# Reordering the drain of a software-pipelined attention and FFN kernel: last-step statistics, last-chunk FFN halves and output normalisation across four engines

A Trainium2 kernel in raw Bass, reviewed for correctness before it was run.

## The reference

~~~python
import numpy as np
import jax
import jax.numpy as jnp
def _softmax(x, axis=-1):
    return jax.nn.softmax(x, axis=axis)
def _gelu(x):
    return jax.nn.gelu(x, approximate=True)
def _silu(x):
    return jax.nn.silu(x)
def _sigmoid(x):
    return jax.nn.sigmoid(x)
def _layernorm(x, axis=-1, eps=1e-05):
    m = jnp.mean(x, axis=axis, keepdims=True)
    v = jnp.var(x, axis=axis, keepdims=True)
    return (x - m) / jnp.sqrt(v + eps)
def _scatter_add(tgt, idx, src, axis=0):
    return tgt.at[idx].add(src)
def _segment_sum(src, seg, n):
    return jax.ops.segment_sum(src, seg, n)
kernel_name = 'mk_seq_postln_d1_jaxref_r8_f4a712'
def setup_inputs(seed: int=0):
    np.random.seed(seed)
    _w = jnp.asarray
    def _L0_attn_setup():
        import jax, jax.numpy as jnp
        import numpy as np
        B, T, DM = (2, 256, 128)
        DH = 128
        NH = DM // DH
        ROTARY_BASE = 10000.0
        def fractional_rope(x, base):
            dh = x.shape[-1]
            rot, skip = jnp.split(x, 2, axis=-1)
            width = rot.shape[-1]
            half = width // 2
            t = rot.shape[-2]
            positions = jnp.arange(t)[:, None]
            dims = jnp.arange(half)
            ang_freqs = jnp.power(base, -dims / half)[None, :]
            radians = positions * ang_freqs
            cos = jnp.cos(radians).astype(x.dtype)
            sin = jnp.sin(radians).astype(x.dtype)
            even, odd = jnp.split(rot, 2, axis=-1)
            r_even = even * cos - odd * sin
            r_odd = even * sin + odd * cos
            return jnp.concatenate([r_even, r_odd, skip], axis=-1)
        key = jax.random.key(seed)
        ks = jax.random.split(key, 5)
        scale = (1.0 / DM) ** 0.5
        x = jax.random.normal(ks[0], (B, T, DM), dtype=jnp.float32)
        wq = jax.random.normal(ks[1], (NH, DM, DH), dtype=jnp.float32) * scale
        wk = jax.random.normal(ks[2], (NH, DM, DH), dtype=jnp.float32) * scale
        wv = jax.random.normal(ks[3], (NH, DM, DH), dtype=jnp.float32) * scale
        wo = jax.random.normal(ks[4], (NH * DH, DM), dtype=jnp.float32) * (1.0 / (NH * DH)) ** 0.5
        return {'x': x, 'wq': wq, 'wk': wk, 'wv': wv, 'wo': wo}
    _L0_attn_in = _L0_attn_setup()
    def _L0_ffn_setup():
        import jax, jax.numpy as jnp
        import numpy as np
        def _binarize(w):
            alpha = jax.lax.stop_gradient(jnp.mean(jnp.abs(w), axis=1, keepdims=True))
            bw = alpha * jnp.sign(w)
            return w + jax.lax.stop_gradient(bw - w)
        key = jax.random.key(seed)
        k1, k2, k3, k4, k5 = jax.random.split(key, 5)
        D, H = (128, 512)
        x = jax.random.normal(k1, (64, 196, D), dtype=jnp.float32)
        w1 = jax.random.normal(k2, (H, D), dtype=jnp.float32) * 0.02
        b1 = jax.random.normal(k3, (H,), dtype=jnp.float32) * 0.02
        w2 = jax.random.normal(k4, (D, H), dtype=jnp.float32) * 0.02
        b2 = jax.random.normal(k5, (D,), dtype=jnp.float32) * 0.02
        return {'x': x, 'w1': w1, 'b1': b1, 'w2': w2, 'b2': b2}
    _L0_ffn_in = _L0_ffn_setup()
    _d = {'L0_attn_x': _L0_attn_in['x'], 'L0_attn_wq': _L0_attn_in['wq'], 'L0_attn_wk': _L0_attn_in['wk'], 'L0_attn_wv': _L0_attn_in['wv'], 'L0_attn_wo': _L0_attn_in['wo'], 'L0_ffn_w1': _L0_ffn_in['w1'], 'L0_ffn_b1': _L0_ffn_in['b1'], 'L0_ffn_w2': _L0_ffn_in['w2'], 'L0_ffn_b2': _L0_ffn_in['b2']}
    _x0 = _d['L0_attn_x']
    _d['L0_attn_x'] = jax.random.normal(jax.random.fold_in(jax.random.key(seed), 1), (8, 1024, 128), dtype=_x0.dtype)
    del _x0
    return _d
def reference(L0_attn_x, L0_attn_wq, L0_attn_wk, L0_attn_wv, L0_attn_wo, L0_ffn_w1, L0_ffn_b1, L0_ffn_w2, L0_ffn_b2):
    def _L0_attn_ref(x, wq, wk, wv, wo):
        import jax, jax.numpy as jnp
        import numpy as np
        B, T, DM = (2, 256, 128)
        DH = 128
        NH = DM // DH
        ROTARY_BASE = 10000.0
        def fractional_rope(x, base):
            dh = x.shape[-1]
            rot, skip = jnp.split(x, 2, axis=-1)
            width = rot.shape[-1]
            half = width // 2
            t = rot.shape[-2]
            positions = jnp.arange(t)[:, None]
            dims = jnp.arange(half)
            ang_freqs = jnp.power(base, -dims / half)[None, :]
            radians = positions * ang_freqs
            cos = jnp.cos(radians).astype(x.dtype)
            sin = jnp.sin(radians).astype(x.dtype)
            even, odd = jnp.split(rot, 2, axis=-1)
            r_even = even * cos - odd * sin
            r_odd = even * sin + odd * cos
            return jnp.concatenate([r_even, r_odd, skip], axis=-1)
        b, t, dm = x.shape
        q = jnp.einsum('btd,hdk->bhtk', x, wq)
        k = jnp.einsum('btd,hdk->bhtk', x, wk)
        v = jnp.einsum('btd,hdk->bhtk', x, wv)
        q = fractional_rope(q, ROTARY_BASE)
        k = fractional_rope(k, ROTARY_BASE)
        inv_sqrt_dh = DH ** (-0.5)
        q = q * inv_sqrt_dh
        k = k * inv_sqrt_dh
        s = jnp.einsum('bhik,bhjk->bhij', q, k)
        i = jnp.arange(t)[:, None]
        j = jnp.arange(t)[None, :]
        mask = jnp.less(i, j).astype(s.dtype)
        s = s - 1e+30 * mask
        p = jax.nn.softmax(s, axis=-1)
        o = jnp.einsum('bhij,bhjv->bihv', p, v)
        o = jnp.reshape(o, (b, t, NH * DH))
        return jnp.einsum('bto,od->btd', o, wo)
    def _L0_ffn_ref(x, w1, b1, w2, b2):
        import jax, jax.numpy as jnp
        import numpy as np
        def _binarize(w):
            alpha = jax.lax.stop_gradient(jnp.mean(jnp.abs(w), axis=1, keepdims=True))
            bw = alpha * jnp.sign(w)
            return w + jax.lax.stop_gradient(bw - w)
        bw1 = _binarize(w1)
        h = jnp.einsum('bsd,hd->bsh', x, bw1) + b1
        h = jax.nn.gelu(h, approximate=False)
        bw2 = _binarize(w2)
        out = jnp.einsum('bsh,dh->bsd', h, bw2) + b2
        return out
    x = L0_attn_x
    x = _layernorm(x + _L0_attn_ref(x, L0_attn_wq, L0_attn_wk, L0_attn_wv, L0_attn_wo), axis=-1)
    x = _layernorm(x + _L0_ffn_ref(x, L0_ffn_w1, L0_ffn_b1, L0_ffn_w2, L0_ffn_b2), axis=-1)
    return x
_drawn_inputs = setup_inputs
def setup_inputs(seed=0):
    import zlib
    import numpy as np
    out = dict(_drawn_inputs(seed))
    spreads = {}
    factors = {'L0_attn_wq': 6.157, 'L0_attn_wk': 6.087, 'L0_ffn_b1': 8.0, 'L0_ffn_b2': 2.786}
    for name, (base, spread) in spreads.items():
        noise = np.random.default_rng([zlib.crc32(name.encode()), seed]).standard_normal(out[name].shape)
        drawn = base * np.exp(spread * noise) if base else spread * noise
        out[name] = jnp.asarray(drawn.astype(out[name].dtype))
    for name, factor in factors.items():
        out[name] = (out[name] * factor).astype(out[name].dtype)
    return out
~~~

## The kernel before

This version passed the check below.

Parts that the change does not touch are left out, as marked.

~~~python
import numpy as np
import concourse.bass as bass
from concourse import mybir
from contextlib import ExitStack
F32 = mybir.dt.float32
F32R = mybir.dt.float32r
BF16 = mybir.dt.bfloat16
ALU = mybir.AluOpType
ACT = mybir.ActivationFunctionType
AX = mybir.AxisListType
LN_EPS = 1e-5
MASKED = -1e30
def attention_ffn_kernel(nc, x, wq, wk, wv, wo, w1, b1, w2, b2, cos_t, sin_t, out):
    B, T, D = x.shape
    H = w1.shape[0]
    P = 128
    NT = T // P
    NF = H // P
    BANK = 512
    TG = BANK // P
    NG = NT // TG
    ROT = D // 2
    HALF = ROT // 2
    ROW = [P * (r * (r + 1) // 2) for r in range(NT + 1)]
    KEYS = [TG * (g + 1) for g in range(NG)]
    NPT = sum(KEYS)
    ACT_PT = NPT - 4
    DVE_PT = NPT - ACT_PT
    LN_STEPS = 9
    FACTOR_STEPS = 7
    MEAN, VAR, RSTD = 2, 7, 8
    ctx = ExitStack()
    with ctx:
        def sb(name, shape, dt=F32):
            return ctx.enter_context(nc.sbuf_tensor(name, shape, dt))
        def sem(name):
            return ctx.enter_context(nc.semaphore(name))
# ... lines 38 to 96 left out
        wide = [ctx.enter_context(nc.psum_tensor(f"wide{i}", [P, 2 * BANK], F32)) for i in range(2)]
        turn = [ctx.enter_context(nc.psum_tensor(f"turn{i}", [P, BANK], F32)) for i in range(2)]
        acc = [ctx.enter_context(nc.psum_tensor(f"acc{i}", [P, BANK], F32)) for i in range(2)]
# ... lines 100 to 124 left out
        def halves(h):
            return slice(h * BANK, (h + 1) * BANK)
        def tiles(h):
            return range(TG * h, TG * (h + 1))
        x1_last = xq
# ... lines 130 to 136 left out
        def _(sp):
# ... lines 138 to 148 left out
            def step(b):
# ... lines 150 to 153 left out
                if has_a:
                    if not (isinstance(b, int) and b == 0):
                        sp.wait_ge(s_res1, at(NT, (b, 0), 0))
                    sp.dma_start(xa[:, :, :], x[b].rearrange("(n p) d -> p n d", p=P)).then_inc(s_xa_in, 16)
                if has_z:
                    sp.wait_ge(s_y, at(1, (b, -3), 1))
                    sp.dma_start(out[b - 3].rearrange("(n p) d -> p n d", p=P), y_out[:, :, :]).then_inc(s_stored, 16)
            run_steps(sp, step)
            for c in (z5, z6):
                sp.wait_ge(s_y, at(1, c, 1))
                sp.dma_start(out[c[0]].rearrange("(n p) d -> p n d", p=P), y_out[:, :, :]).then_inc(s_stored, 16)
            for h in range(NG):
                sp.wait_ge(s_y, at(1, z7, h + 1))
                sp.dma_start(out[B - 1][halves(h), :].rearrange("(n p) d -> p n d", p=P),
                             y_out[:, TG * h:TG * (h + 1), :]).then_inc(s_stored, 16)
            sp.wait_ge(s_stored, 16 * (B - 1 + NG))
        @block.gpsimd
        def _(pool):
            pool.memset(ident[:, :], 0.0).then_inc(s_const, 1)
            pool.memset(ident_bf[:, :], 0.0).then_inc(s_const, 1)
            pool.memset(mask_bf[:, :], 0.0).then_inc(s_const, 1)
            for c, value in ((minus_half[:, :], -0.5), (halves_c[:, :, :], 0.5), (inv_d_c[:, :], 1.0 / D),
                             (eps_c[:, :], LN_EPS)):
                pool.memset(c, value).then_inc(s_const, 1)
            pool.wait_ge(s_const, 7)
            for m in (ident, ident_bf):
                pool.affine_select(out=m[:, :], in_=m[:, :], compare_op=ALU.not_equal, fill=1.0,
                                   base=0, pattern=[[-1, P]], channel_multiplier=1).then_inc(s_const, 1)
            pool.affine_select(out=mask_bf[:, :], in_=mask_bf[:, :], compare_op=ALU.is_ge, fill=MASKED,
                               base=0, pattern=[[-1, P]], channel_multiplier=1).then_inc(s_const, 1)
            def norm_factors(stat, ln, done, c):
                def after(n):
                    pool.wait_ge(done, at(LN_STEPS, c, n))
                mean_e, m2_e, mean_o, m2_o = (stat[:, :, j] for j in (1, 2, 4, 5))
                total, diff, mean, half, m2, part, half2, var, rstd = (ln[:, j, :] for j in range(LN_STEPS))
                pool.tensor_tensor(total, mean_e, mean_o, ALU.add).then_inc(done, 1)
                pool.tensor_tensor(diff, mean_e, mean_o, ALU.subtract).then_inc(done, 1)
                pool.tensor_tensor(m2, m2_e, m2_o, ALU.add).then_inc(done, 1)
                after(2)
                pool.tensor_tensor(ln[:, 2:4, :], ln[:, 0:2, :], halves_c[:, :, :], ALU.mult).then_inc(done, 1)
                after(3)
                pool.tensor_tensor(part, m2, inv_d_c[:, :], ALU.mult).then_inc(done, 1)
                after(4)
                pool.tensor_tensor(half2, half, half, ALU.mult).then_inc(done, 1)
                after(6)
                pool.tensor_tensor(var, part, half2, ALU.add).then_inc(done, 1)
                after(7)
                pool.tensor_tensor(var, var, eps_c[:, :], ALU.add).then_inc(done, 1)
                after(8)
                pool.tensor_tensor(rstd, var, minus_half[:, :], ALU.pow).then_inc(done, 1)
            def step(b):
                has_q, has_a, has_f, has_o, has_z = stages(b)
                q, f, z = (b, 1), (b, -1), (b, -3)
                if has_z:
                    pool.wait_ge(s_stat2, at(1, z, 1))
                    norm_factors(stat2, ln2, s_ln2, z)
                if has_f:
                    pool.wait_ge(s_stat1, at(1, f, 1))
                    norm_factors(stat1, ln1, s_ln1, f)
                if isinstance(b, int) and b == B - 1:
                    pool.wait_ge(s_stat2, at(1, z5, 1))
                    norm_factors(stat2, ln2, s_ln2, z5)
                if has_q:
                    for h in range(NG):
                        rows = slice(2 * TG * h, 2 * TG * (h + 1))
                        pool.wait_ge(s_rot_mul, at(NG, q, h + 1))
                        pool.tensor_tensor(qk_tok[:, rows, 0:ROT], rot_cos[:, rows, :], rot_sin[:, rows, :],
                                           ALU.add).then_inc(s_rot_add, 1)
                if has_f:
                    for j in range(0, NF, 2 if not has_q else 1):
                        pool.wait_ge(s_hid_hi, at(NF, f, j + 1))
                        pool.tensor_tensor(hid_lo[:, j, :], hid[:, j, :], hid_hi[:, j, :].bitcast(F32),
                                           ALU.subtract).then_inc(s_hid_lo, 1)
            run_steps(pool, step)
            def rstd(ln, h, n, k=1):
                pool.wait_ge(s_factors, FACTOR_STEPS * (n + 1))
                ts = slice(TG * h, TG * (h + k))
                pool.tensor_tensor(ln[:, RSTD, ts], ln[:, VAR, ts], minus_half[:, ts], ALU.pow).then_inc(s_rstd, 1)
            def hidden_low(h):
                for j in range(0, NF, 2):
                    pool.wait_ge(s_hid_hi, at(NF, z7, NF * h + j + 1))
                    pool.tensor_tensor(hid_lo[:, j, halves(h)], hid[:, j, halves(h)],
                                       hid_hi[:, j, halves(h)].bitcast(F32), ALU.subtract).then_inc(s_hid_lo, 1)
            rstd(ln1, 0, 0)
            rstd(ln1, 1, 1)
            hidden_low(0)
            hidden_low(1)
            rstd(ln2, 0, 2, NG)
            rstd(ln2, 0, 3)
            rstd(ln2, 1, 4)
        def slot_of_probT(g, j):
            return sum(KEYS[:g]) + j
        @block.tensor
        def _(pe):
            pe.wait_ge(s_const, 10)
            def setup_turn_wv():
                pe.wait_ge(s_w_in, 16 * 6)
                pe.transpose(acc[1][:, 0:P], wv_sb[:, :], ident[:, :]).then_inc(s_prep_pe, 1)
            def setup_turn_sgn1():
                pe.wait_ge(s_prep, 1)
                for f in range(NF):
# ... lines 255 to 259 left out
            def setup_turn_sgn2():
                pe.wait_ge(s_prep, 4)
                blocks = sgn2[:, :].rearrange("d (p f) -> d f p", f=NF)
                for f in range(NF):
                    ins = pe.transpose(acc[1][:, f * P:(f + 1) * P], blocks[:, f, :], ident[:, :])
                ins.then_inc(s_prep_pe, 1)
            def step(b):
                has_q, has_a, has_f, has_o, has_z = stages(b)
                q, a, f, o, z = (b, 1), (b, 0), (b, -1), (b, -2), (b, -3)
                def scores(r):
# ... lines 270 to 275 left out
                    elif has_o:
                        pe.wait_ge(s_gelu, at(NF, o, 3 + r))
                    me = slice(r * P, (r + 1) * P)
                    parts = [(qkT_hi, qkT_hi), (qkT_hi, qkT_lo), (qkT_lo, qkT_hi)]
                    for lo in range(0, (r + 1) * P, BANK):
# ... lines 281 to 288 left out
                    ins.then_inc(s_score, 1)
                def turn_x1(h):
                    pe.wait_ge(s_x1, at(NG, f, h + 1))
                    wait_probT_read(1, h)
                    for t in range(TG):
                        ins = pe.transpose(turn[h][:, t * P:(t + 1) * P], x1[:, TG * h + t, :], ident[:, :])
                    ins.then_inc(s_x1T, 1)
                def wait_probT_read(g, j):
# ... lines 297 to 299 left out
                    else:
                        pe.wait_ge(s_probT_dve, at(DVE_PT, a, u + 1 - ACT_PT))
                def turn_prob(g, j):
                    u = slot_of_probT(g, j)
                    pe.wait_ge(s_exp, at(NT, a, TG * (g + 1)))
                    if g == 1 and j in (0, 1) and has_o:
                        pe.wait_ge(s_res2, at(NG, o, j + 1))
                    elif g == 1 and j in (0, 1):
                        pe.wait_ge(s_xT_lo, at(NG, q, j + 1))
                    elif g == 1 and j in (2, 3) and has_f:
                        pe.wait_ge(s_x1T_lo, at(NG, f, j - 1))
                    elif u >= 2:
                        wait_probT_read(g if j >= 2 else g - 1, j - 2 if j >= 2 else KEYS[g - 1] - 2 + j)
# ... lines 313 to 317 left out
                def weigh(g, j, c):
# ... lines 319 to 325 left out
                    else:
                        pe.wait_ge(s_probT_dve, at(DVE_PT, c, u + 1 - ACT_PT))
                    lo = max(j - TG * g, 0) * P
                    ins = pe.matmul(acc[g][:, lo:BANK], xa[:, j, :], probT[g][:, j, lo:BANK],
# ... lines 330 to 338 left out
                def turn_x(h):
# ... lines 340 to 344 left out
                    ins.then_inc(s_xT, 1)
                def up(j):
                    if j == 0:
                        pe.wait_ge(s_x1T_hi, at(NG, f, NG))
                        pe.wait_ge(s_x1T_lo, at(NG, f, NG))
                    if j >= 2:
                        pe.wait_ge(s_gelu, at(NF, f, j - 1))
# ... lines 352 to 373 left out
                def down(h):
                    pe.wait_ge(s_res1, at(NT, f, TG * (h + 1)))
                    cols = slice(h * BANK, (h + 1) * BANK)
                    for j in range(NF):
# ... lines 378 to 382 left out
                def turn_qk(n):
# ... lines 384 to 393 left out
                    ins.then_inc(s_qkT, 1)
                def turn_y(h):
                    pe.wait_ge(s_y_out, at(NG, o, h + 1))
                    if has_q:
# ... lines 398 to 494 left out
            def weigh(j):
                pe.wait_ge(s_probT_dve if slot_of_probT(1, j) >= ACT_PT else s_probT_act,
                           at(DVE_PT, z7, slot_of_probT(1, j) + 1 - ACT_PT) if slot_of_probT(1, j) >= ACT_PT
                           else at(ACT_PT, z7, slot_of_probT(1, j) + 1))
# ... lines 499 to 503 left out
            def down(j, h, dst, pool_count, dve_count):
# ... lines 505 to 510 left out
                if j == NF - 1:
                    ins.then_inc(s_down, 1)
            def turn_y(h, c):
                pe.wait_ge(s_y_out, at(NG, c, h + 1))
                for t in range(TG):
                    me = slice((TG * h + t) * P, (TG * h + t + 1) * P)
                    ins = pe.transpose(turn[h][:, t * P:(t + 1) * P], yT[:, me], ident[:, :])
                ins.then_inc(s_yT, 1)
            def turn_x1(h):
                pe.wait_ge(s_x1, at(NG, z7, h + 1))
                for t in range(TG):
                    ins = pe.transpose(turn[h][:, t * P:(t + 1) * P], x1_last[:, TG * h + t, :], ident[:, :])
                ins.then_inc(s_x1T, 1)
            def up(h):
                pe.wait_ge(s_x1T_hi, at(NG, z7, h + 1))
                pe.wait_ge(s_x1T_lo, at(NG, z7, h + 1))
                for j in range(NF):
                    if h > 0:
                        pe.wait_ge(s_gelu, at(NF, z7, j + 1))
                    bank = wide[j % 2][:, halves(j // 2)]
                    pe.matmul(bank, sgn1T[:, j, :], x1T_hi[:, halves(h)], start=True, stop=False)
                    pe.matmul(bank, sgn1T[:, j, :], x1T_lo[:, halves(h)], start=False, stop=True).then_inc(s_up, 1)
            for j in range(KEYS[1]):
                weigh(j)
            pe.wait_ge(s_probT_dve, at(DVE_PT, z7, DVE_PT - 1))
            turn_x1(0)
            pe.wait_ge(s_px_out, at(NG, z7, 2))
            for t in range(TG):
                ins = pe.matmul(acc[1][:, t * D:(t + 1) * D], pxT[:, 1, t * P:(t + 1) * P], wvo[:, :],
                                start=True, stop=True)
            ins.then_inc(s_proj, 1)
            pe.wait_ge(s_gelu, at(NF, z6, 3))
            for j in range(NF):
                for h in range(NG):
                    down(j, h, wide[0][:, halves(h)], at(NF, z6, j // 2 + 1), j // 2 + 1)
            pe.wait_ge(s_y_out, at(NG, z6, NG))
            pe.wait_ge(s_gelu, at(NF, z6, NF))
            up(0)
            pe.wait_ge(s_x1T_lo, at(NG, z7, 1))
            turn_y(0, z6)
            pe.wait_ge(s_probT_dve, at(DVE_PT, z7, DVE_PT))
            turn_y(1, z6)
            pe.wait_ge(s_res2, at(NG, z6, 2))
            turn_x1(1)
            up(1)
            for h in range(NG):
                pe.wait_ge(s_res1, at(NT, z7, TG * (h + 1)))
                for j in range(NF):
                    n = 2 * (h + 1) + j // 2 + 1
                    down(j, h, acc[h][:, :], at(NF, z6, n), n)
            pe.wait_ge(s_res2, at(NG, z6, 1))
            turn_y(0, z7)
            pe.wait_ge(s_x1T_lo, at(NG, z7, NG))
            turn_y(1, z7)
        @block.scalar
        def _(act):
            def step(b):
                has_q, has_a, has_f, has_o, has_z = stages(b)
                q, a, f, o, z = (b, 1), (b, 0), (b, -1), (b, -2), (b, -3)
                def exponentials(r):
                    if r == 0 and not (isinstance(b, int) and b == 0):
                        act.wait_ge(s_rinv, at(1, a, 0))
                    act.wait_ge(s_max, at(NT, a, r + 1))
                    act.activation(prob[:, ROW[r]:ROW[r + 1]], wide[r % 2][:, 0:(r + 1) * P], ACT.Exp,
                                   bias=negmax[:, r:r + 1], accum_out=rowsum[:, r:r + 1]).then_inc(s_exp, 1)
                def probT_out(g, j):
# ... lines 577 to 579 left out
                def high_part(dst, src, ready, per, c, k, done):
                    act.wait_ge(ready, at(per, c, k))
                    act.activation(dst, src, ACT.Copy).then_inc(done, 1)
                def gelu(j):
                    act.wait_ge(s_up, at(NF, f, j + 1))
                    act.activation(hid[:, j, :], wide[j % 2][:, :], ACT.Gelu, bias=b1_sb[:, j:j + 1],
# ... lines 586 to 636 left out
                if has_f:
                    if isinstance(b, int) and b == 1:
                        act.wait_ge(s_weights, 1)
                    gelu(0)
                if has_f:
                    gelu(1)
                if has_q:
                    qkT_high(0)
                    qkT_high(1)
                if has_f:
                    gelu(2)
                    gelu(3)
                if has_q:
                    qkT_high(2)
                    qkT_high(3)
            run_steps(act, step)
            def y_out_half(h, src, c):
                act.wait_ge(s_down, at(NG, c, h + 1))
                act.activation(yT[:, halves(h)], src, ACT.Identity, bias=b2_sb[:, 0:1],
                               scale=alpha2[:, 0:1]).then_inc(s_y_out, 1)
            def x1T_high(h):
                act.wait_ge(s_x1T, at(NG, z7, h + 1))
                act.activation(x1T_hi[:, halves(h)], turn[h][:, :], ACT.Copy).then_inc(s_x1T_hi, 1)
            def gelu(h):
                for j in range(NF):
                    act.wait_ge(s_up, at(NF, z7, NF * h + j + 1))
                    act.activation(hid[:, j, halves(h)], wide[j % 2][:, halves(j // 2)], ACT.Gelu,
                                   bias=b1_sb[:, j:j + 1], scale=alpha1[:, j:j + 1]).then_inc(s_gelu, 1)
            act.wait_ge(s_px, at(NG, z7, 2))
            act.activation(pxT[:, 1, :], acc[1][:, :], ACT.Copy).then_inc(s_px_out, 1)
            x1T_high(0)
            for h in range(NG):
                y_out_half(h, wide[0][:, halves(h)], z6)
            gelu(0)
            x1T_high(1)
            gelu(1)
            for h in range(NG):
                y_out_half(h, acc[h][:, :], z7)
        @block.vector
        def _(dve):
            dve.wait_ge(s_wqk_in, 32)
            dve.tensor_scalar(wqk[:, 0:D], wqk[:, 0:D], 1.0 / D, None, ALU.mult).then_inc(s_prep_dve, 1)
            dve.wait_ge(s_prep_dve, 1)
            dve.tensor_copy(wqk_hi[:, :], wqk[:, :]).then_inc(s_prep_dve, 1)
            dve.wait_ge(s_prep_dve, 2)
            dve.tensor_tensor(wqk_lo[:, :], wqk[:, :], wqk_hi[:, :].bitcast(F32), ALU.subtract).then_inc(s_prep_dve, 1)
            def setup_signs1():
                dve.wait_ge(s_w_in, 16 * 6)
                dve.tensor_scalar(neg1[:, :, :], w1_sb[:, :, :], 0.0, None, ALU.is_lt).then_inc(s_prep_dve, 1)
                dve.tensor_scalar(neg2[:, :], w2_sb[:, :], 0.0, None, ALU.is_lt).then_inc(s_prep_dve, 1)
                dve.wait_ge(s_prep_dve, 5)
                dve.scalar_tensor_tensor(sgn1[:, :, :], w1_sb[:, :, :], 0.0, neg1[:, :, :], ALU.is_gt,
                                         ALU.subtract).then_inc(s_prep, 1)
            def setup_wvT():
                dve.wait_ge(s_prep_pe, 1)
                dve.tensor_copy(wvT[:, :], acc[1][:, 0:P]).then_inc(s_prep, 1)
            def setup_signs2():
                dve.scalar_tensor_tensor(sgn2[:, :], w2_sb[:, :], 0.0, neg2[:, :], ALU.is_gt,
                                         ALU.subtract).then_inc(s_prep, 1)
                dve.wait_ge(s_prep_pe, 2)
                dve.tensor_copy(sgn1T[:, :, :].rearrange("p f m -> p (f m)"), acc[0][:, :])
            def setup_wvo():
                dve.wait_ge(s_prep_pe, 3)
                dve.tensor_copy(wvo[:, :], acc[1][:, P:P + D]).then_inc(s_prep, 1)
            def setup_magnitudes():
                dve.tensor_reduce(sum1[:, :], w1_sb[:, :, :], axis=AX.X, op=ALU.add, apply_absolute_value=True).then_inc(s_prep_dve, 1)
                dve.tensor_reduce(sum2[:, :], w2_sb[:, :], axis=AX.X, op=ALU.add, apply_absolute_value=True).then_inc(s_prep_dve, 1)
            def setup_last():
                dve.wait_ge(s_prep_dve, 7)
                dve.tensor_scalar(alpha1[:, :], sum1[:, :], 1.0 / D, None, ALU.mult)
                dve.tensor_scalar(alpha2[:, :], sum2[:, :], 1.0 / H, None, ALU.mult)
                dve.wait_ge(s_prep_pe, 4)
                dve.tensor_copy(sgn2T[:, :, :].rearrange("p f m -> p (f m)"), acc[1][:, :]).then_inc(s_weights, 1)
            def hidden_low(j, n, cols=slice(0, T)):
                dve.wait_ge(s_hid_hi, at(NF, z6, n))
                dve.tensor_tensor(hid_lo[:, j, cols], hid[:, j, cols], hid_hi[:, j, cols].bitcast(F32),
                                  ALU.subtract).then_inc(s_hid_lo_dve, 1)
            def step(b):
                has_q, has_a, has_f, has_o, has_z = stages(b)
                q, a, f, o, z = (b, 1), (b, 0), (b, -1), (b, -2), (b, -3)
                def row_max(r):
                    dve.wait_ge(s_score, at(NT, a, r + 1))
                    dve.tensor_reduce(negmax[:, r:r + 1], wide[r % 2][:, 0:(r + 1) * P], axis=AX.X, op=ALU.max,
                                      negate=True).then_inc(s_max, 1)
                def low_part(dst, src, high, ready, per, c, k, done):
                    dve.wait_ge(ready, at(per, c, k))
                    dve.tensor_tensor(dst, src, high.bitcast(F32), ALU.subtract).then_inc(done, 1)
                def probT_copy(g, j):
                    dve.wait_ge(s_probT, at(NPT, a, slot_of_probT(g, j) + 1))
                    lo = max(j - TG * g, 0) * P
                    dve.tensor_copy(probT[g][:, j, lo:BANK], turn[j % 2][:, lo:BANK]).then_inc(s_probT_dve, 1)
                def hidden_high(j, c):
                    dve.wait_ge(s_gelu, at(NF, c, j + 1))
                    dve.tensor_copy(hid_hi[:, j, :], hid[:, j, :]).then_inc(s_hid_hi, 1)
                def rotate(h):
                    rows = slice(2 * TG * h, 2 * TG * (h + 1))
                    pairs = wide[h][:, :].rearrange("p (n d) -> p n d", d=D)
                    cos_h = cos_sb[:, :, :, :].rearrange("p n j d -> p (n j) d")[:, rows, :]
                    sin_h = sin_sb[:, :, :, :].rearrange("p n j d -> p (n j) d")[:, rows, :]
                    if isinstance(b, int) and b == -1 and h == 0:
                        dve.wait_ge(s_table_in, 32)
                    dve.wait_ge(s_qk, at(NG, q, h + 1))
                    dve.tensor_tensor(rot_cos[:, rows, :], pairs[:, :, 0:ROT], cos_h, ALU.mult)
                    dve.tensor_tensor(rot_sin[:, rows, 0:HALF], pairs[:, :, HALF:ROT], sin_h[:, :, 0:HALF], ALU.mult)
                    dve.tensor_tensor(rot_sin[:, rows, HALF:ROT], pairs[:, :, 0:HALF], sin_h[:, :, HALF:ROT],
                                      ALU.mult).then_inc(s_rot_mul, 1)
                def residual1(g, c):
                    dve.wait_ge(s_proj, at(NG, c, g + 1))
                    dve.wait_ge(s_rinv, at(1, c, 1))
                    if g == 0 and has_f:
                        dve.wait_ge(s_x1, at(NG, f, NG))
                    for t in range(TG * g, TG * (g + 1)):
                        c = t - TG * g
                        dve.scalar_tensor_tensor(res1[:, t, :], acc[g][:, c * D:(c + 1) * D], rinv[:, t:t + 1],
                                                 xa[:, t, :], ALU.mult, ALU.add).then_inc(s_res1, 1)
                def residual2(h):
                    dve.wait_ge(s_yT, at(NG, o, h + 1))
                    if h == 0 and has_z:
                        dve.wait_ge(s_y, at(1, z, 1))
                    dve.tensor_tensor(res2[:, TG * h:TG * (h + 1), :],
                                      turn[h][:, :].rearrange("p (n d) -> p n d", d=D),
                                      x1[:, TG * h:TG * (h + 1), :], ALU.add).then_inc(s_res2, 1)
                def statistics(res, stat, ready, per, c, done):
                    dve.wait_ge(ready, at(per, c, per))
                    for t in range(NT):
                        ins = dve.bn_stats(stat[:, t, :], res[:, t, :])
                    ins.then_inc(done, 1)
                def normalize(dst, res, ln, t):
                    return dve.tensor_scalar(dst[:, t, :], res[:, t, :], ln[:, MEAN, t:t + 1],
                                             ln[:, RSTD, t:t + 1], ALU.subtract, ALU.mult)
                def qkT_low(n):
                    h, j = n // 2, n % 2
                    low_part(qkT_lo[:, j, halves(h)], turn[j][:, :], qkT_hi[:, j, halves(h)],
                             s_qkT_hi, 2 * NG, q, n + 1, s_qkT_lo)
                def norm2_out(c, first=False):
                    dve.wait_ge(s_ln2, at(LN_STEPS, c, LN_STEPS))
                    if not first:
                        dve.wait_ge(s_stored, at(16, c, 0))
                    for t in range(NT):
                        ins = normalize(y_out, res2, ln2, t)
                    ins.then_inc(s_y, 1)
                if has_o:
                    hidden_high(3, o)
# ... lines 780 to 819 left out
                if has_f:
                    dve.wait_ge(s_ln1, at(LN_STEPS, f, LN_STEPS))
                    if has_o:
                        dve.wait_ge(s_res2, at(NG, o, NG))
                    for h in range(NG):
                        for t in range(TG * h, TG * (h + 1)):
                            ins = normalize(x1, res1, ln1, t)
                        ins.then_inc(s_x1, 1)
                if has_a:
                    dve.wait_ge(s_exp, at(NT, a, NT))
                    if has_f:
                        dve.wait_ge(s_res1, at(NT, f, NT))
                    dve.reciprocal(rinv[:, :], rowsum[:, :]).then_inc(s_rinv, 1)
                if has_q:
                    rotate(0)
                if has_f:
                    for h in range(NG):
                        low_part(x1T_lo[:, halves(h)], turn[h][:, :], x1T_hi[:, halves(h)], s_x1T_hi, NG, f, h + 1, s_x1T_lo)
                if has_q:
                    rotate(1)
                if last:
                    statistics(res2, stat2, s_res2, NG, z5, s_stat2)
                if has_a:
                    residual1(0, a)
                    for j in range(4, 8):
                        probT_copy(1, j)
                if last:
                    norm2_out(z5)
                if has_f:
                    hidden_high(0, f)
                    hidden_high(1, f)
                if has_f and not has_q:
                    hidden_low(1, 2)
                if has_q:
                    qkT_low(0)
                    qkT_low(1)
                if has_f:
                    hidden_high(2, f)
                if has_q:
                    qkT_low(2)
                    qkT_low(3)
            run_steps(dve, step)
            def bn(stat, res, h):
                for t in tiles(h):
                    ins = dve.bn_stats(stat[:, t, :], res[:, t, :])
                ins.then_inc(s_stats_tail, 1)
            def factors(stat, ln, h, n, k=1):
                ts = slice(TG * h, TG * (h + k))
                def after(i):
                    dve.wait_ge(s_factors, FACTOR_STEPS * n + i)
                dve.wait_ge(s_stats_tail, n + 1)
                mean_e, m2_e, mean_o, m2_o = (stat[:, ts, j] for j in (1, 2, 4, 5))
                total, diff, mean, _, m2, square, _, var, _ = (ln[:, j, ts] for j in range(LN_STEPS))
                dve.tensor_tensor(total, mean_e, mean_o, ALU.add).then_inc(s_factors, 1)
                dve.tensor_tensor(diff, mean_e, mean_o, ALU.subtract).then_inc(s_factors, 1)
                dve.tensor_tensor(m2, m2_e, m2_o, ALU.add).then_inc(s_factors, 1)
                after(1)
                dve.tensor_scalar(mean, total, 0.5, None, ALU.mult).then_inc(s_factors, 1)
                after(2)
                dve.scalar_tensor_tensor(square, diff, 0.25, diff, ALU.mult, ALU.mult).then_inc(s_factors, 1)
                after(5)
                dve.scalar_tensor_tensor(var, m2, 1.0 / D, square, ALU.mult, ALU.add).then_inc(s_factors, 1)
                after(6)
                dve.tensor_scalar(var, var, LN_EPS, None, ALU.add).then_inc(s_factors, 1)
            def normalized(dst, res, ln, h):
                for t in tiles(h):
                    ins = dve.tensor_scalar(dst[:, t, :], res[:, t, :], ln[:, MEAN, t:t + 1],
                                            ln[:, RSTD, t:t + 1], ALU.subtract, ALU.mult)
                return ins
            def residual2(h, c, x1):
                dve.wait_ge(s_yT, at(NG, c, h + 1))
                dve.tensor_tensor(res2[:, TG * h:TG * (h + 1), :], turn[h][:, :].rearrange("p (n d) -> p n d", d=D),
                                  x1[:, TG * h:TG * (h + 1), :], ALU.add).then_inc(s_res2, 1)
            def norm2(c, n):
                dve.wait_ge(s_res2, at(NG, c, NG))
                for t in range(NT):
                    ins = dve.bn_stats(stat2[:, t, :], res2[:, t, :])
                ins.then_inc(s_stats_tail, 1)
                factors(stat2, ln2, 0, n, NG)
            def norm2_out(c, n):
                dve.wait_ge(s_rstd, n + 1)
                dve.wait_ge(s_stored, at(16, c, 0))
                normalized(y_out, res2, ln2, 0)
                normalized(y_out, res2, ln2, 1).then_inc(s_y, 1)
            def hidden(h):
                for j in range(NF):
                    dve.wait_ge(s_gelu, at(NF, z7, NF * h + j + 1))
                    dve.tensor_copy(hid_hi[:, j, halves(h)], hid[:, j, halves(h)]).then_inc(s_hid_hi, 1)
                    if j % 2 == 1:
                        hidden_low(j, NF * (h + 1) + j + 1, halves(h))
            def x1T_low(h):
                dve.wait_ge(s_x1T_hi, at(NG, z7, h + 1))
                dve.tensor_tensor(x1T_lo[:, halves(h)], turn[h][:, :], x1T_hi[:, halves(h)].bitcast(F32),
                                  ALU.subtract).then_inc(s_x1T_lo, 1)
            dve.wait_ge(s_res1, at(NT, z7, TG))
            bn(stat1, res1, 0)
            factors(stat1, ln1, 0, 0)
            dve.wait_ge(s_gelu, at(NF, z6, NF))
            dve.tensor_copy(hid_hi[:, NF - 1, :], hid[:, NF - 1, :]).then_inc(s_hid_hi, 1)
            dve.wait_ge(s_rstd, 1)
            normalized(x1_last, res1, ln1, 0).then_inc(s_x1, 1)
            hidden_low(NF - 1, NF)
            x1T_low(0)
            dve.wait_ge(s_proj, at(NG, z7, 2))
            for t in tiles(1):
                c = t - TG
                dve.scalar_tensor_tensor(res1[:, t, :], acc[1][:, c * D:(c + 1) * D], rinv[:, t:t + 1],
                                         xa[:, t, :], ALU.mult, ALU.add).then_inc(s_res1, 1)
            dve.wait_ge(s_res1, at(NT, z7, NT))
            bn(stat1, res1, 1)
            factors(stat1, ln1, 1, 1)
            dve.wait_ge(s_rstd, 2)
            normalized(x1_last, res1, ln1, 1).then_inc(s_x1, 1)
            dve.wait_ge(s_y, at(1, z5, 1))
            residual2(0, z6, x1)
            residual2(1, z6, x1)
            hidden(0)
            x1T_low(1)
            norm2(z6, 2)
            hidden(1)
            norm2_out(z6, 2)
            dve.wait_ge(s_y, at(1, z6, 1))
            for h in range(NG):
                residual2(h, z7, x1_last)
                dve.wait_ge(s_res2, at(NG, z7, h + 1))
                bn(stat2, res2, h)
                factors(stat2, ln2, h, 3 + h)
                dve.wait_ge(s_rstd, 4 + h)
                if h == 0:
                    dve.wait_ge(s_stored, at(16, z7, 0))
                normalized(y_out, res2, ln2, h).then_inc(s_y, 1)
def rotation_tables(T, D, base=10000.0):
    P = 128
    half = D // 4
    freqs = np.power(np.float32(base), -np.arange(half, dtype=np.float32) / np.float32(half), dtype=np.float32)
    radians = np.arange(T, dtype=np.float32)[:, None] * freqs[None, :]
    cos, sin = np.cos(radians), np.sin(radians)
    tables = []
    for halves in ((cos, cos), (-sin, sin)):
        rows = np.concatenate(halves, axis=1).reshape(T // P, P, 1, 2 * half)
        tables.append(np.ascontiguousarray(np.broadcast_to(rows, (T // P, P, 2, 2 * half)).transpose(1, 0, 2, 3)))
    return tables
_INS = ['L0_attn_x', 'L0_attn_wq', 'L0_attn_wk', 'L0_attn_wv', 'L0_attn_wo',
        'L0_ffn_w1', 'L0_ffn_b1', 'L0_ffn_w2', 'L0_ffn_b2']
def kernel(**inputs):
# ... lines 965 to 970 left out
    for name, a in given.items():
        arrays[f"in_{name}_dram"] = a
        args.append(nc.dram_tensor(f"in_{name}_dram", a.shape, mybir.dt.from_np(a.dtype), kind="ExternalInput").ap())
    shape = given['L0_attn_x'].shape
    args.append(nc.dram_tensor("out_0_dram", shape, F32, kind="ExternalOutput").ap())
# ... lines 976 to 979 left out
~~~

## The change

The change shortens the serial tail after the last pipeline step. The first-half layer-norm factors of chunk 7 move into step 7, and the output normalisation of chunk 5 is deferred to a less critical point. The second-half transpose of chunk 7's x1 is brought ahead of chunk 6's y transposes, so `up(1)` can start sooner. GELU and the hidden split are divided into blocks so that ScalarE, VectorE and GpSimd interleave. The arithmetic itself is meant to stay the same.

~~~diff
--- before.py
+++ after.py
@@ -200,8 +200,12 @@
                 after(7)
                 pool.tensor_tensor(var, var, eps_c[:, :], ALU.add).then_inc(done, 1)
                 after(8)
                 pool.tensor_tensor(rstd, var, minus_half[:, :], ALU.pow).then_inc(done, 1)
+            def rstd(ln, h, n, k=1):
+                pool.wait_ge(s_factors, FACTOR_STEPS * (n + 1))
+                ts = slice(TG * h, TG * (h + k))
+                pool.tensor_tensor(ln[:, RSTD, ts], ln[:, VAR, ts], minus_half[:, ts], ALU.pow).then_inc(s_rstd, 1)
             def step(b):
                 has_q, has_a, has_f, has_o, has_z = stages(b)
                 q, f, z = (b, 1), (b, -1), (b, -3)
                 if has_z:
@@ -219,27 +223,25 @@
                         pool.wait_ge(s_rot_mul, at(NG, q, h + 1))
                         pool.tensor_tensor(qk_tok[:, rows, 0:ROT], rot_cos[:, rows, :], rot_sin[:, rows, :],
                                            ALU.add).then_inc(s_rot_add, 1)
                 if has_f:
+                    if isinstance(b, int) and b == B - 1:
+                        rstd(ln1, 0, 0)
                     for j in range(0, NF, 2 if not has_q else 1):
                         pool.wait_ge(s_hid_hi, at(NF, f, j + 1))
                         pool.tensor_tensor(hid_lo[:, j, :], hid[:, j, :], hid_hi[:, j, :].bitcast(F32),
                                            ALU.subtract).then_inc(s_hid_lo, 1)
             run_steps(pool, step)
-            def rstd(ln, h, n, k=1):
-                pool.wait_ge(s_factors, FACTOR_STEPS * (n + 1))
-                ts = slice(TG * h, TG * (h + k))
-                pool.tensor_tensor(ln[:, RSTD, ts], ln[:, VAR, ts], minus_half[:, ts], ALU.pow).then_inc(s_rstd, 1)
-            def hidden_low(h):
-                for j in range(0, NF, 2):
+            def hidden_low(h, blocks):
+                for j in blocks:
                     pool.wait_ge(s_hid_hi, at(NF, z7, NF * h + j + 1))
                     pool.tensor_tensor(hid_lo[:, j, halves(h)], hid[:, j, halves(h)],
                                        hid_hi[:, j, halves(h)].bitcast(F32), ALU.subtract).then_inc(s_hid_lo, 1)
-            rstd(ln1, 0, 0)
             rstd(ln1, 1, 1)
-            hidden_low(0)
-            hidden_low(1)
+            hidden_low(0, (0, 2))
+            hidden_low(1, (0,))
             rstd(ln2, 0, 2, NG)
+            hidden_low(1, (2,))
             rstd(ln2, 0, 3)
             rstd(ln2, 1, 4)
         def slot_of_probT(g, j):
             return sum(KEYS[:g]) + j
@@ -545,24 +547,22 @@
                     down(j, h, wide[0][:, halves(h)], at(NF, z6, j // 2 + 1), j // 2 + 1)
             pe.wait_ge(s_y_out, at(NG, z6, NG))
             pe.wait_ge(s_gelu, at(NF, z6, NF))
             up(0)
+            pe.wait_ge(s_probT_dve, at(DVE_PT, z7, DVE_PT))
+            turn_x1(1)
             pe.wait_ge(s_x1T_lo, at(NG, z7, 1))
             turn_y(0, z6)
-            pe.wait_ge(s_probT_dve, at(DVE_PT, z7, DVE_PT))
+            up(1)
             turn_y(1, z6)
-            pe.wait_ge(s_res2, at(NG, z6, 2))
-            turn_x1(1)
-            up(1)
             for h in range(NG):
                 pe.wait_ge(s_res1, at(NT, z7, TG * (h + 1)))
                 for j in range(NF):
                     n = 2 * (h + 1) + j // 2 + 1
                     down(j, h, acc[h][:, :], at(NF, z6, n), n)
-            pe.wait_ge(s_res2, at(NG, z6, 1))
-            turn_y(0, z7)
-            pe.wait_ge(s_x1T_lo, at(NG, z7, NG))
-            turn_y(1, z7)
+            for h in range(NG):
+                pe.wait_ge(s_res2, at(NG, z6, h + 1))
+                turn_y(h, z7)
         @block.scalar
         def _(act):
             def step(b):
                 has_q, has_a, has_f, has_o, has_z = stages(b)
@@ -656,21 +656,22 @@
                                scale=alpha2[:, 0:1]).then_inc(s_y_out, 1)
             def x1T_high(h):
                 act.wait_ge(s_x1T, at(NG, z7, h + 1))
                 act.activation(x1T_hi[:, halves(h)], turn[h][:, :], ACT.Copy).then_inc(s_x1T_hi, 1)
-            def gelu(h):
-                for j in range(NF):
+            def gelu(h, blocks):
+                for j in blocks:
                     act.wait_ge(s_up, at(NF, z7, NF * h + j + 1))
                     act.activation(hid[:, j, halves(h)], wide[j % 2][:, halves(j // 2)], ACT.Gelu,
                                    bias=b1_sb[:, j:j + 1], scale=alpha1[:, j:j + 1]).then_inc(s_gelu, 1)
             act.wait_ge(s_px, at(NG, z7, 2))
             act.activation(pxT[:, 1, :], acc[1][:, :], ACT.Copy).then_inc(s_px_out, 1)
             x1T_high(0)
             for h in range(NG):
                 y_out_half(h, wide[0][:, halves(h)], z6)
-            gelu(0)
+            gelu(0, range(2))
             x1T_high(1)
-            gelu(1)
+            gelu(0, range(2, NF))
+            gelu(1, range(NF))
             for h in range(NG):
                 y_out_half(h, acc[h][:, :], z7)
         @block.vector
         def _(dve):
@@ -706,8 +707,30 @@
                 dve.tensor_scalar(alpha1[:, :], sum1[:, :], 1.0 / D, None, ALU.mult)
                 dve.tensor_scalar(alpha2[:, :], sum2[:, :], 1.0 / H, None, ALU.mult)
                 dve.wait_ge(s_prep_pe, 4)
                 dve.tensor_copy(sgn2T[:, :, :].rearrange("p f m -> p (f m)"), acc[1][:, :]).then_inc(s_weights, 1)
+            def statistics_tail(stat, res, h):
+                for t in tiles(h):
+                    ins = dve.bn_stats(stat[:, t, :], res[:, t, :])
+                ins.then_inc(s_stats_tail, 1)
+            def factors(stat, ln, h, n, k=1):
+                ts = slice(TG * h, TG * (h + k))
+                def after(i):
+                    dve.wait_ge(s_factors, FACTOR_STEPS * n + i)
+                dve.wait_ge(s_stats_tail, n + 1)
+                mean_e, m2_e, mean_o, m2_o = (stat[:, ts, j] for j in (1, 2, 4, 5))
+                total, diff, mean, _, m2, square, _, var, _ = (ln[:, j, ts] for j in range(LN_STEPS))
+                dve.tensor_tensor(total, mean_e, mean_o, ALU.add).then_inc(s_factors, 1)
+                dve.tensor_tensor(diff, mean_e, mean_o, ALU.subtract).then_inc(s_factors, 1)
+                dve.tensor_tensor(m2, m2_e, m2_o, ALU.add).then_inc(s_factors, 1)
+                after(1)
+                dve.tensor_scalar(mean, total, 0.5, None, ALU.mult).then_inc(s_factors, 1)
+                after(2)
+                dve.scalar_tensor_tensor(square, diff, 0.25, diff, ALU.mult, ALU.mult).then_inc(s_factors, 1)
+                after(5)
+                dve.scalar_tensor_tensor(var, m2, 1.0 / D, square, ALU.mult, ALU.add).then_inc(s_factors, 1)
+                after(6)
+                dve.tensor_scalar(var, var, LN_EPS, None, ALU.add).then_inc(s_factors, 1)
             def hidden_low(j, n, cols=slice(0, T)):
                 dve.wait_ge(s_hid_hi, at(NF, z6, n))
                 dve.tensor_tensor(hid_lo[:, j, cols], hid[:, j, cols], hid_hi[:, j, cols].bitcast(F32),
                                   ALU.subtract).then_inc(s_hid_lo_dve, 1)
@@ -843,9 +866,11 @@
                     residual1(0, a)
                     for j in range(4, 8):
                         probT_copy(1, j)
                 if last:
-                    norm2_out(z5)
+                    dve.wait_ge(s_res1, at(NT, z7, TG))
+                    statistics_tail(stat1, res1, 0)
+                    factors(stat1, ln1, 0, 0)
                 if has_f:
                     hidden_high(0, f)
                     hidden_high(1, f)
                 if has_f and not has_q:
@@ -858,30 +883,8 @@
                 if has_q:
                     qkT_low(2)
                     qkT_low(3)
             run_steps(dve, step)
-            def bn(stat, res, h):
-                for t in tiles(h):
-                    ins = dve.bn_stats(stat[:, t, :], res[:, t, :])
-                ins.then_inc(s_stats_tail, 1)
-            def factors(stat, ln, h, n, k=1):
-                ts = slice(TG * h, TG * (h + k))
-                def after(i):
-                    dve.wait_ge(s_factors, FACTOR_STEPS * n + i)
-                dve.wait_ge(s_stats_tail, n + 1)
-                mean_e, m2_e, mean_o, m2_o = (stat[:, ts, j] for j in (1, 2, 4, 5))
-                total, diff, mean, _, m2, square, _, var, _ = (ln[:, j, ts] for j in range(LN_STEPS))
-                dve.tensor_tensor(total, mean_e, mean_o, ALU.add).then_inc(s_factors, 1)
-                dve.tensor_tensor(diff, mean_e, mean_o, ALU.subtract).then_inc(s_factors, 1)
-                dve.tensor_tensor(m2, m2_e, m2_o, ALU.add).then_inc(s_factors, 1)
-                after(1)
-                dve.tensor_scalar(mean, total, 0.5, None, ALU.mult).then_inc(s_factors, 1)
-                after(2)
-                dve.scalar_tensor_tensor(square, diff, 0.25, diff, ALU.mult, ALU.mult).then_inc(s_factors, 1)
-                after(5)
-                dve.scalar_tensor_tensor(var, m2, 1.0 / D, square, ALU.mult, ALU.add).then_inc(s_factors, 1)
-                after(6)
-                dve.tensor_scalar(var, var, LN_EPS, None, ALU.add).then_inc(s_factors, 1)
             def normalized(dst, res, ln, h):
                 for t in tiles(h):
                     ins = dve.tensor_scalar(dst[:, t, :], res[:, t, :], ln[:, MEAN, t:t + 1],
                                             ln[:, RSTD, t:t + 1], ALU.subtract, ALU.mult)
@@ -900,54 +903,57 @@
                 dve.wait_ge(s_rstd, n + 1)
                 dve.wait_ge(s_stored, at(16, c, 0))
                 normalized(y_out, res2, ln2, 0)
                 normalized(y_out, res2, ln2, 1).then_inc(s_y, 1)
-            def hidden(h):
-                for j in range(NF):
+            def hidden(h, blocks):
+                for j in blocks:
                     dve.wait_ge(s_gelu, at(NF, z7, NF * h + j + 1))
                     dve.tensor_copy(hid_hi[:, j, halves(h)], hid[:, j, halves(h)]).then_inc(s_hid_hi, 1)
                     if j % 2 == 1:
                         hidden_low(j, NF * (h + 1) + j + 1, halves(h))
             def x1T_low(h):
                 dve.wait_ge(s_x1T_hi, at(NG, z7, h + 1))
                 dve.tensor_tensor(x1T_lo[:, halves(h)], turn[h][:, :], x1T_hi[:, halves(h)].bitcast(F32),
                                   ALU.subtract).then_inc(s_x1T_lo, 1)
-            dve.wait_ge(s_res1, at(NT, z7, TG))
-            bn(stat1, res1, 0)
-            factors(stat1, ln1, 0, 0)
+            dve.wait_ge(s_rstd, 1)
+            normalized(x1_last, res1, ln1, 0).then_inc(s_x1, 1)
             dve.wait_ge(s_gelu, at(NF, z6, NF))
             dve.tensor_copy(hid_hi[:, NF - 1, :], hid[:, NF - 1, :]).then_inc(s_hid_hi, 1)
-            dve.wait_ge(s_rstd, 1)
-            normalized(x1_last, res1, ln1, 0).then_inc(s_x1, 1)
             hidden_low(NF - 1, NF)
+            dve.wait_ge(s_ln2, at(LN_STEPS, z5, LN_STEPS))
+            dve.wait_ge(s_stored, at(16, z5, 0))
+            normalized(y_out, res2, ln2, 0)
+            normalized(y_out, res2, ln2, 1).then_inc(s_y, 1)
             x1T_low(0)
             dve.wait_ge(s_proj, at(NG, z7, 2))
             for t in tiles(1):
                 c = t - TG
                 dve.scalar_tensor_tensor(res1[:, t, :], acc[1][:, c * D:(c + 1) * D], rinv[:, t:t + 1],
                                          xa[:, t, :], ALU.mult, ALU.add).then_inc(s_res1, 1)
             dve.wait_ge(s_res1, at(NT, z7, NT))
-            bn(stat1, res1, 1)
+            statistics_tail(stat1, res1, 1)
             factors(stat1, ln1, 1, 1)
             dve.wait_ge(s_rstd, 2)
             normalized(x1_last, res1, ln1, 1).then_inc(s_x1, 1)
+            hidden(0, range(2))
+            x1T_low(1)
+            hidden(0, range(2, NF))
             dve.wait_ge(s_y, at(1, z5, 1))
             residual2(0, z6, x1)
             residual2(1, z6, x1)
-            hidden(0)
-            x1T_low(1)
             norm2(z6, 2)
-            hidden(1)
+            hidden(1, range(2))
             norm2_out(z6, 2)
+            hidden(1, range(2, NF))
             dve.wait_ge(s_y, at(1, z6, 1))
             for h in range(NG):
                 residual2(h, z7, x1_last)
                 dve.wait_ge(s_res2, at(NG, z7, h + 1))
-                bn(stat2, res2, h)
+                statistics_tail(stat2, res2, h)
                 factors(stat2, ln2, h, 3 + h)
+            dve.wait_ge(s_stored, at(16, z7, 0))
+            for h in range(NG):
                 dve.wait_ge(s_rstd, 4 + h)
-                if h == 0:
-                    dve.wait_ge(s_stored, at(16, z7, 0))
                 normalized(y_out, res2, ln2, h).then_inc(s_y, 1)
 def rotation_tables(T, D, base=10000.0):
     P = 128
     half = D // 4
~~~

## The check

The check is the build for the chip, then a run in the instruction-level simulator with its race detector on. The run must end, and the outputs must be finite and agree with the reference within bounds. The ways it can end:

A. it passes
B. a data race: two accesses to the same memory (SBUF, PSUM or DRAM) that nothing orders, a PSUM bank conflict among them
C. a semaphore race: a wait that different increments can meet, or an increment or clear that is not ordered with a wait and can change what the wait sees
D. deadlock or hang: instructions wait on each other for ever, whether the build finds the cycle, the simulator stops, or the run times out
E. NaN or inf turns up in an output or on the way
F. wrong values: finite, but they differ from the reference by more than the check allows
G. a read of memory that was never written or still holds another tile's data, or an access out of bounds
H. the build refuses the kernel: no space, an operand or instruction that the hardware rules do not allow, or a check of the builder such as low-precision accumulation
I. the chip stops the program with an error

## The review, before the run

The dimensions are NT=8, NF=4, NG=2, TG=4 and DVE_PT=4. In step 7, a is chunk 7, f is z6, o is z5 and z is chunk 4.

**`turn` banks (PE writes, ACT and DVE read).** This is the riskiest reorder.
- `turn_x1(1)` now writes `turn[1]` before `turn_y(1, z6)`. The last user of `turn[1]` is probT j=7, the fourth DVE copy. The wait `s_probT_dve, at(DVE_PT, z7, DVE_PT)` now sits directly in front of the write.
- `turn_y(0, z6)` overwrites `turn[0]`, which held x1 half 0. `up(0)` waited for `s_x1T_hi` 1 and `s_x1T_lo` 1, so both readers are done.
- `turn_y(1, z6)` follows `up(1)`, which waits for `s_x1T_hi` 2 and `s_x1T_lo` 2.
- `turn_y(h, z7)` waits for `s_res2, at(NG, z6, h + 1)`, the only reader of the z6 contents. The dropped waits are covered.

**`wide` banks.** `up(0)` follows `s_y_out` z6 2 and `s_gelu` z6 4. In `up(1)`, block j waits for `s_gelu, at(NF, z7, j + 1)`, the reader of exactly that bank. ACT still emits gelu in the order half 0 j=0..3, then half 1, so the split at `range(2)` does not change the counts.

**`hid`, `hid_hi`, `hid_lo`.** `hidden(0, ...)` now runs before `residual2` of z6, so the old ordering through `s_yT` is gone. It still waits for z7's gelu. ACT issues that after `y_out_half` has waited for `s_down` z6 2, and `s_down` is on the last z6 matmul. All z6 reads are therefore over. Pool's `s_hid_lo` increments are z6: 1, 2; half 0: 3, 4; half 1: 5, 6. `n = 2 * (h + 1) + j // 2 + 1` gives 3, 4, 5, 6. The DVE count follows the same sequence.

**`ln1`, `stat1`, `res1` moved into step 7.** DVE has already waited for `s_ln1` z6 9, so Pool has finished with `stat1` and `ln1`. The z6 normalisation is earlier in DVE order, and `residual1(0, a)` waits for its `s_x1`. `statistics_tail` follows `s_res1, at(NT, z7, TG)`. The early `x1_last` write reuses `xq`, whose last transposes belong to step 6.

**`ln2`, `stat2`, `res2`, `y_out`.** The z5 normalisation still waits for `s_ln2` z5 9 and `s_stored` 16*5. `residual2` of z6 waits for `s_y` z5. `norm2` reuses `stat2` only after the `s_ln2` wait. At the end, DVE's `factors(stat2, ln2, 1, 4)` can overlap Pool's `rstd(ln2, 0, 3)`. DVE writes columns 4:8, while Pool reads VAR and writes RSTD in columns 0:4, so no bytes are shared. Both z7 `y_out` halves follow `s_stored` 16*7.

**Semaphore counts.**
- `s_stats_tail` goes 1..5 for n=0..4.
- `s_factors` reaches 7, 14, 21, 28, 35, as Pool's `FACTOR_STEPS * (n + 1)` expects.
- `s_rstd` goes 1..5 in Pool order, and DVE waits for 1, 2, 3, 4, 5. Each has one incrementing engine.

**Deadlock.** This place deserves the least trust: the Pool and DVE interleave.
- In step 7, Pool blocks in `rstd(ln1, 0, 0)` before z6's `hid_lo`. DVE issues the factors before `hidden_high(0, f)` and needs nothing from Pool between them.
- In the tail, Pool's `hidden_low(1, (0,))` precedes `rstd(ln2, 0, 2, NG)`. DVE runs `norm2`, then `hidden(1, range(2))`, and only then `norm2_out(z6, 2)`. The remaining `hidden_low(1, (2,))` comes after on both sides.
- ACT's `x1T_high(1)` after two gelus needs `turn_x1(1)`. That needs `s_x1` 2, which DVE issues before `hidden(0, range(2))`.
- `up(1)` needs `x1T_low(1)` and half 0's gelus. `residual2(1, z6)` comes after both in DVE order. No cycle is left.
- SP's z4 and z5 stores wait for earlier `s_y` values, behind SP's own `s_res1` wait of step 7.

**Scoping and numerics.** `rstd`, `factors` and `statistics_tail` are defined before `step`. The local `rstd` in `norm_factors` shadows only inside that function. `normalized` is defined before its z5 use. Operands and operations are unchanged, and no new uninitialised read appears.

Chances: A 89%, B 4%, C 1%, D 3%, E 0.5%, F 1%, G 0.5%, H 0.5%, I 0.5%.

Forecast: A

## The result

The version passed the check.

## An earlier try

An earlier version of this change deadlocked:

~~~text
DeadlockException: Deadlock detected!
simulate(): machine quiescent with 18 timeline(s) still parked — deadlock:
  core 0 I-124: parked on SemWait { wait: SyncWait { sync_type: semaphore, id: 148, ant_name: Some("s_y"), wait_mode: sem_ge_imm, wait_value: Some(7), wait_reg: None }, receive_overhead_ns: 0 }
  core 0 I-2284: parked on DeviceAcquire { device: Engine { engine: PE, component: WAIT_STAGE }, role: OTHER, parts: DeviceParts { mask: 65535, mode: 0 } }
  core 0 I-2284: parked on SemWait { wait: SyncWait { sync_type: semaphore, id: 150, ant_name: Some("s_hid_lo"), wait_mode: sem_ge_imm, wait_value: Some(30), wait_reg: None }, receive_overhead_ns: 29 }
  core 0 I-2285: parked on DeviceAcquire { device: Engine { engine: PE, component: WAIT_STAGE }, role: OTHER, parts: DeviceParts { mask: 65535, mode: 0 } }
  core 0 I-2287: parked on DeviceAcquire { device: Engine { engine: PE, component: WAIT_STAGE }, role: OTHER, parts: DeviceParts { mask: 65535, mode: 0 } }
  core 0 I-2288: parked on DeviceAcquire { device: Engine { engine: PE, component: WAIT_STAGE }, role: OTHER, parts: DeviceParts { mask: 65535, mode: 0 } }
[cut]
~~~

From that version to this one:

~~~diff
--- before.py
+++ after.py
@@ -225,27 +225,28 @@
                                            ALU.add).then_inc(s_rot_add, 1)
                 if has_f:
                     if isinstance(b, int) and b == B - 1:
                         rstd(ln1, 0, 0)
                     for j in range(0, NF, 2 if not has_q else 1):
                         pool.wait_ge(s_hid_hi, at(NF, f, j + 1))
                         pool.tensor_tensor(hid_lo[:, j, :], hid[:, j, :], hid_hi[:, j, :].bitcast(F32),
                                            ALU.subtract).then_inc(s_hid_lo, 1)
             run_steps(pool, step)
-            def hidden_low(h):
-                for j in range(0, NF, 2):
+            def hidden_low(h, blocks):
+                for j in blocks:
                     pool.wait_ge(s_hid_hi, at(NF, z7, NF * h + j + 1))
                     pool.tensor_tensor(hid_lo[:, j, halves(h)], hid[:, j, halves(h)],
                                        hid_hi[:, j, halves(h)].bitcast(F32), ALU.subtract).then_inc(s_hid_lo, 1)
             rstd(ln1, 1, 1)
-            hidden_low(0)
-            hidden_low(1)
+            hidden_low(0, (0, 2))
+            hidden_low(1, (0,))
             rstd(ln2, 0, 2, NG)
+            hidden_low(1, (2,))
             rstd(ln2, 0, 3)
             rstd(ln2, 1, 4)
         def slot_of_probT(g, j):
             return sum(KEYS[:g]) + j
         @block.tensor
         def _(pe):
             pe.wait_ge(s_const, 10)
             def setup_turn_wv():
                 pe.wait_ge(s_w_in, 16 * 6)
~~~

## Which parts matter

Each of these was run through the same check:

- the change without its part at lines 228 to 555 (from `def rstd(ln, h, n, k=1):`) of the kernel before: failed with a data race ("RaceCondition: Single-core race (core 0) / WRITE(ln1) without proper synchronization with prior op READ(ln1) which is DVE instruction #541, but this WRITE is only synchronized with DVE instructions through #540. / Prior Instruction I-3518 : DVE TensorScalarPtr wait:S[s_rstd]>=1 out=[dt.float32@xq_set:[[1024, 128], [1, 128]]] in=[dt.float32@res1_set:[[1024, 128], [1, 128]], dt.float32@ln1_set+16:[[72, 128], [1, 1]], dt.float32@ln1_set+64:[[72, 128], [1, 1]]] op0=AluOpType.subtract reverse0=False op1=AluOpType.mult reverse1=False apply_transpose=False is_t")

## Why

Two of the risky places are decided by runs. The others rest on the printed code and on the passing run.

**Split of the hidden blocks between DVE and Pool.** DVE runs `norm2(z6, 2)`, `hidden(1, range(2))`, `norm2_out(z6, 2)` and `hidden(1, range(2, NF))`, in that order. `norm2_out` waits for `s_rstd` 3, which is Pool's third `rstd`, `rstd(ln2, 0, 2, NG)`. In this version, of half 1, Pool issues `hidden_low(1, (0,))` before it and `hidden_low(1, (2,))` after it.

The earlier try had the same DVE order, since the diff from it touches Pool alone. There Pool's order put all of `hidden_low(1)` before that `rstd`. Its j=2 waits for `NF * h + j + 1` = 7 copies of chunk 7. DVE's copies before `norm2_out` are four for half 0 and two for half 1, which makes 6; the seventh stands after `norm2_out`. So Pool waited for DVE's seventh copy, and DVE waited for the `rstd` behind Pool's wait.

The message fits. Pool increments `s_hid_lo` four times for each of chunks 0 to 5, twice for chunk 6, and four times in the tail, which makes 30. PE was parked on 30, the very increment of that j=2. The `s_y` wait for 7 fits chunk 6's store. The entries for Pool and DVE are not in the printed part of the list.

**One `rstd(ln1, 0, 0)`.** The change moves this call into the step with `b == B - 1` and removes it from the tail. The run without the part at lines 228 to 555 put the old tail call back beside the new one. It raced on `ln1` against the DVE normalisation, whose operands are `ln1_set+16` and `ln1_set+64`. With rows of 8 these are MEAN and RSTD of tile 0. The writer is not printed; the repeated call is the Pool write after the steps that covers that RSTD column, because `rstd(ln1, 1, 1)` writes only columns 4 to 7. A second call would also raise `s_rstd` to 2 before the second half's value exists.

**Transpose buffers.** `turn_x1(1)` now comes before both chunk 6 y transposes.
- The previous reader of `turn[1]` is the last DVE probability copy, and `pe.wait_ge(s_probT_dve, at(DVE_PT, z7, DVE_PT))` stands directly in front.
- `turn_y(1, z6)` follows `up(1)`, which waits for both the high and the low part of half 1.
- Had the old `pe.wait_ge(s_res2, at(NG, z6, 2))` stayed before `turn_x1(1)`, PE would wait for a residual that needs `turn_y(1, z6)`, which now stands later in PE's own order. That would be a deadlock (not run).

**Hidden buffers without the residual in front.** `hidden(0, ...)` overwrites `hid_hi` before chunk 6's residuals. It waits for chunk 7's gelu. ACT issues that gelu after `y_out_half` has waited for both `s_down` increments of chunk 6, so PE's reads are finished. A chunk 7 gelu moved before `y_out_half` would hang, since PE issues `up(0)` after `pe.wait_ge(s_y_out, at(NG, z6, NG))` (not run).

**Final factors.** `factors(stat2, ln2, 1, 4)` may run beside `rstd(ln2, 0, 3)`, but it uses columns 4 to 7 and Pool uses 0 to 3. Both halves of `y_out` follow `dve.wait_ge(s_stored, at(16, z7, 0))`.

The PE reorder was not isolated by a run of its own: the run with the part left out stopped at the `ln1` race first. The last reads of `xq`, which `x1_last` overwrites, stand in lines left out, so only the passing run covers them.

## On a chip

The pass does not show that the tail is faster on a chip. The Trainium skill's SBUF page says a DVE instruction with two SBUF inputs and a GpSimd instruction that reads SBUF lock each other out, and this tail runs such subtractions on both engines; how often they meet on silicon is not shown.

## The review in hindsight

The review was right, and the deciding step was the deadlock part. It placed `hidden_low(1, (0,))` before `rstd(ln2, 0, 2, NG)`, DVE's `hidden(1, range(2))` before `norm2_out(z6, 2)`, and noted "The remaining `hidden_low(1, (2,))` comes after on both sides." That pairing is exactly what the earlier try lacked. The review also named this interleave as the place deserving the least trust.

The line "`s_rstd` goes 1..5 in Pool order" covers the second sensitive point, a single `rstd(ln1, 0, 0)`.

One statement outran the printed text: that the last transposes of `xq` belong to step 6. The body of `turn_x` is left out, so this could not be read there.

## What to carry to other kernels

When one engine's loop is split around a wait, find the partner loop on every other engine and check whether it must be split at the same place. Count which increment each wait needs, and whether it stands before or after the holder's own wait. When an instruction is moved into an earlier phase, check that the old copy is gone: a second copy can write the buffer again without order, and it adds one to its semaphore.
